# A change to a kernel

A Trainium2 kernel in raw Bass. Each change is traced through the code before it is run; then its result is given, and at the end why.

## The inputs

From the reference program:

~~~python
kernel_name = 'mk_seq_preln_d4_jaxref_r8_3e2077'
~~~

The reference program's inputs, by name, type and shape:

~~~text
L0_attn_x: float32 [16, 256, 128]
L0_attn_WQ: float32 [128, 128]
L0_attn_WK: float32 [128, 128]
L0_attn_WV: float32 [128, 128]
L0_attn_WO: float32 [128, 128]
L0_ffn_Wr: float32 [128, 8]
L0_ffn_br: float32 [8]
L0_ffn_W1: float32 [8, 128, 512]
L0_ffn_b1: float32 [8, 512]
L0_ffn_W2: float32 [8, 512, 128]
L0_ffn_b2: float32 [8, 128]
L1_attn_Wq: float32 [128, 128]
L1_attn_Wk: float32 [128, 128]
L1_attn_Wv: float32 [128, 128]
L1_attn_Wo: float32 [128, 128]
L1_ffn_g1: float32 [128]
L1_ffn_g2: float32 [128]
L1_ffn_Wq: float32 [128, 128]
L1_ffn_Wkc: float32 [32, 128]
L1_ffn_Wvc: float32 [32, 128]
L1_ffn_Wo: float32 [128, 128]
L1_ffn_Wr: float32 [8, 128]
L1_ffn_expert_bias: float32 [8]
L1_ffn_sW1: float32 [128, 128]
L1_ffn_sW2: float32 [128, 128]
L1_ffn_sW3: float32 [128, 128]
L1_ffn_eW1: float32 [8, 128, 128]
L1_ffn_eW2: float32 [8, 128, 128]
L1_ffn_eW3: float32 [8, 128, 128]
L2_attn_wqkv: float32 [128, 384]
L2_attn_wo: float32 [128, 128]
L2_ffn_n1_w: float32 [128]
L2_ffn_qkv_w: float32 [384, 128]
L2_ffn_o_w: float32 [128, 128]
L2_ffn_n2_w: float32 [128]
L2_ffn_gate_w: float32 [8, 128]
L2_ffn_up_w: float32 [512, 128]
L2_ffn_down_w: float32 [128, 512]
L3_attn_w_qkv: float32 [384, 128]
L3_attn_b_qkv: float32 [384]
L3_attn_w_out: float32 [128, 128]
L3_attn_b_out: float32 [128]
L3_ffn_qweights: int32 [6, 128, 128]
L3_ffn_scales: float32 [6, 128, 8]
L3_ffn_biases: float32 [6, 128]
L3_ffn_lora_a: float32 [6, 32, 128]
L3_ffn_lora_b: float32 [6, 128, 32]
L3_ffn_ln_gamma: float32 [3, 128]
L3_ffn_ln_beta: float32 [3, 128]
~~~

## The kernel

This version passes the check below. Parts that the changes do not touch are left out, as marked.

~~~python
from contextlib import ExitStack
import numpy as np
import concourse.bass as bass
from concourse import mybir
ALU = mybir.AluOpType
ACT = mybir.ActivationFunctionType
F32 = mybir.dt.float32
F32R = mybir.dt.float32r
BF16 = mybir.dt.bfloat16
U32 = mybir.dt.uint32
I32 = mybir.dt.int32
AX = mybir.AxisListType
P = 128
BATCH, SEQ = 16, 256
PAIR = 2
TOK = PAIR * SEQ
TILES = TOK // P
PASSES = BATCH // PAIR
HEADS, HD = 16, 8
GROUPS, QUAD = 4, 32
HPG = HEADS // GROUPS
V1 = HD + 1
V2 = 2 * V1
EXPERTS = 8
# ... lines 25 to 27 left out
MQH, MQD = 4, 32
MV1 = MQD + 1
BANKS = 4
# ... lines 31 to 38 left out
STAGES = {
# ... lines 40 to 53 left out
    "causal2": [("g", 1)] + HEADED,
    "mlp": [("g", 1), ("router", EXPERTS), ("up", FF0), ("down", FF0)],
    "arccos": [("q", P), ("k", P), ("v", P), ("o", P), ("bq", 1), ("bk", 1), ("bv", P), ("bo", 1)],
# ... lines 57 to 62 stand in the diff
        first, names = at, {}
        for name, width in parts:
            names[name] = (at, width)
# ... lines 66 to 68 left out
class Turn:
    def __init__(self, register, shift):
        self.register, self.shift = register, shift
    def count(self, per_pass, more):
        fixed = self.shift * per_pass + more
        return fixed if self.register is None else self.register * per_pass + fixed
class Signal:
    def __init__(self, sem, counts, ahead=0):
        self.sem, self.base, self.total, self.ahead = sem, {}, 0, ahead
        for stage in sorted(counts, key=ORDER.index):
            self.base[stage] = self.total
            self.total += counts[stage]
    def at(self, turn, stage, n=1):
        return turn.count(self.total, self.ahead + self.base[stage] + n)
    def before(self, turn):
        return turn.count(self.total, self.ahead)
ORDER = ["load", "causal0", "moe0", "causal1", "mqa", "moe1", "linear", "causal2", "mlp",
         "arccos", "qlora", "block0_in", "block0", "block1_in", "block1", "block2_in", "block2"]
CAUSAL = ("causal0", "causal1", "causal2")
# ... lines 88 to 106 stand in the diff
RESID = ["load", "causal0", "moe0", "causal1", "mqa", "moe1", "linear", "causal2", "mlp", "arccos",
         "block0_in", "block0", "block1_in", "block1", "block2_in", "block2"]
MROUNDS = PAIR * 3
MSETS = MROUNDS * 2
ESETS = PAIR * HPG
TRIOS = (3, 3, 2)
CSETS = GROUPS * len(TRIOS)
HEADW = SEQ + P
QSETS = PAIR * 2
UNITS = PAIR * 2
# ... lines 117 to 146 stand in the diff
    for half in halves:
        for _ in half:
            pass
# ... lines 150 to 206 stand in the diff
        self.part_hi = scratch[:, 6 * TOK:7 * TOK]
        self.parts = {s: [parts[:, j * TOK:(j + 1) * TOK] for j in range(HPG)] for s in HEADED_STAGES}
        self.parts["arccos"] = [] if self.front else [self.y[:], self.z[:], self.sq[:], self.cen[:]]
# ... lines 210 to 215 left out
        self.tmp = scratch[:, 4 * TOK:5 * TOK]
        self.gate = scratch[:, 5 * TOK:7 * TOK].rearrange("p (s t) -> p s t", s=2)
        self.lg, self.pr, self.t8, self.wtok = (sb(n, [P, TILES, EXPERTS]) for n in ("lg", "pr", "t8", "wtok"))
# ... lines 219 to 225 stand in the diff
        self.resid = signal("resid", {r: 1 for r in RESID}, ahead=1)
        self.norm_mean = signal("norm_mean", {n: 1 for n in centred})
        self.norm_sq = signal("norm_sq", {n: 1 for n in norms})
# ... lines 229 to 237 left out
        self.rect_ready = signal("rect_ready", {"linear": 4})
        self.q_ready = signal("q_ready", {s: 2 for s in HEADED_STAGES + ("arccos",)} | {"mqa": 1})
        self.k_ready = signal("k_ready", {s: 2 for s in HEADED_STAGES + ("arccos",)} | {"mqa": 1})
# ... lines 241 to 246 stand in the diff
        self.negm_ready = signal("negm_ready", {s: 1 for s in CAUSAL + ("mqa",)})
        self.score_ps = signal("score_ps", {s: CSETS for s in CAUSAL} | {"linear": 2 * ESETS, "mqa": QSETS, "arccos": 2 * UNITS})
# ... lines 249 to 295 left out
        return self.z if stage in ("mqa", "causal2") else self.x
def build(nc, x_dram, w_dram, qw_dram, out_dram):
    cols, width = columns()
    with ExitStack() as ctx:
        def sb(name, shape, dt=F32):
            return ctx.enter_context(nc.sbuf_tensor(name, shape, dt))
        def sem(name):
# ... lines 303 to 336 stand in the diff
            src, _, centred, _, _, gain = NORMS[n]
            yield
            if centred:
                yield
                pe.wait_ge(*source(h, turn, n))
                nc.tensor.matmul(h.ps[:, centre_bank(n), :], C("centre"), h.buf[src][:], start=True, stop=True)\
                    .then_inc(h.norm_mean.sem, 1)
# ... lines 344 to 350 stand in the diff
            src, _, centred, eps, _, _ = NORMS[n]
            yield
# ... lines 353 to 356 left out
            else:
                yield
                act.wait_ge(*source(h, turn, n))
                nc.scalar.activation(h.sq[:], h.buf[src][:], ACT.Square).then_inc(h.norm_sq.sem, 1)
# ... lines 361 to 364 left out
            if n in TWICE:
                nc.scalar.activation(h.cen[:], h.ps[:, 1, :], ACT.Ln, scale=RMS_SCALE, bias=C("eps56")).then_inc(h.norm_ln.sem, 1)
                nc.scalar.activation(h.sq[:], h.ps[:, 1, :], ACT.Ln, bias=C(eps)).then_inc(h.norm_ln.sem, 1)
# ... lines 368 to 370 left out
            else:
                nc.scalar.activation(h.sq[:], h.ps[:, 1, :], ACT.Ln, bias=C(eps)).then_inc(h.norm_ln.sem, 1)
# ... lines 373 to 375 left out
        def norm_dve(dve, h, turn, n):
            src, dst, centred, _, _, gain = NORMS[n]
            yield
# ... lines 379 to 389 stand in the diff
                centred_x = h.ps[:, centre_bank(n), :]
                nc.vector.scalar_tensor_tensor(out=h.buf[dst][:], in0=centred_x, scalar=W(gain, "g"), in1=h.cen[:],
# ... lines 392 to 395 left out
            elif centred:
                nc.vector.tensor_tensor(h.buf[dst][:], h.ps[:, centre_bank(n), :], h.sq[:], ALU.mult).then_inc(h.norm_out.sem, 1)
# ... lines 398 to 403 stand in the diff
            for t in range(TILES):
                last = nc.tensor.matmul(h.ps[:, bank, t * n:(t + 1) * n], h.xn[:, t * P:(t + 1) * P], w,
                                        start=True, stop=True)
# ... lines 407 to 413 stand in the diff
                    pe.wait_ge(h.norm_out.sem, h.norm_out.at(turn, s, 2))
                last = nc.tensor.matmul(h.ps[:, g, :], W(s, "q")[:, g * P:(g + 1) * P], h.xn[:], start=True, stop=True)
# ... lines 416 to 428 left out
        def high_act(act, ps, high, sign, done):
            nc.scalar.activation(high.bitcast(F32R), ps, ACT.Copy, scale=C(sign)).then_inc(done.sem, 1)
# ... lines 431 to 433 left out
        def headed_project_act(act, h, turn, s):
            for i, (ps_sig, sign, high) in enumerate(((h.q_ps, "q_sign", h.q_high), (h.k_ps, "k_sign", h.k_high))):
                yield
                for c in range(2):
                    two = slice(2 * c, 2 * c + 2)
                    yield
                    act.wait_ge(ps_sig.sem, ps_sig.at(turn, s, c + 1))
                    if s == "linear":
                        nc.scalar.activation(h.rect[:, two, :], h.ps[:, two, :], ACT.Relu).then_inc(h.rect_ready.sem, 1)
# ... lines 443 to 450 left out
            nc.scalar.activation(h.v18[:].rearrange("p t h (c d) -> p (t h) c d", c=2)[:, :, :, 0:HD],
                                 values.unsqueeze(2).broadcast_to([P, TILES * HEADS, 2, HD]), ACT.Copy).then_inc(h.v_ready.sem, 1)
# ... lines 453 to 458 left out
        def split_queries_dve(dve, h, turn, s, src):
            for c in range(2):
                two = slice(2 * c, 2 * c + 2)
# ... lines 462 to 464 left out
        def split_keys_dve(dve, h, turn, s, src):
            for c in range(2):
                two = slice(2 * c, 2 * c + 2)
# ... lines 468 to 470 left out
        def mset(m):
            b, part, js = m // 6, m // 2 % 3, slice(2 * (m % 2), 2 * (m % 2) + 2)
# ... lines 473 to 507 left out
        def max_dve(dve, h, turn, s):
            for m in range(MSETS):
# ... lines 510 to 515 stand in the diff
                                        AX.X, ALU.max, negate=True).then_inc(h.max_done.sem, 1)
            yield from max_end_dve(dve, h, turn, s, MSETS)
# ... lines 518 to 526 left out
        def trio(e):
            g, i = e // len(TRIOS), e % len(TRIOS)
            first = sum(TRIOS[:i])
# ... lines 530 to 606 left out
        def linear_pv_pe(pe, h, turn, s, e):
# ... lines 608 to 616 left out
            for g in range(GROUPS):
                hd = HPG * g + j
                out = h.ps[rows(g, V2), 3, b * SEQ:(b + 1) * SEQ]
                first, second = h.v18[:, 2 * b, hd, :], h.v18[:, 2 * b + 1, hd, :]
# ... lines 621 to 676 left out
        def heads_out_pe(pe, h, turn, s):
            yield
            pe.wait_ge(h.part_ready.sem, h.part_ready.at(turn, s, UNITS if s == "arccos" else HPG))
            for bank, pick, done in ((1, "den", h.den_ps), (0, "dense", h.yT_ps)):
                for j in range(HPG):
                    if s == "arccos":
                        part, chosen = h.parts[s][j], C(pick)[:, j * P:(j + 1) * P]
                    else:
                        part, chosen = h.split_parts[:, j * TOK:(j + 1) * TOK], picks[pick][:, j * P:(j + 1) * P]
                    last = nc.tensor.matmul(h.ps[:, bank, :], chosen, part, start=(j == 0), stop=(j == HPG - 1))
                last.then_inc(done.sem, 1)
            yield
            pe.wait_ge(h.yT_ready.sem, h.yT_ready.at(turn, s))
            nc.tensor.matmul(h.ps[:, 1, :], W(s, "o"), h.xn[:], start=True, stop=True).then_inc(h.o_ps.sem, 1)
        def heads_out_act(act, h, turn, s):
# ... lines 692 to 696 left out
            if s == "linear":
                nc.scalar.activation(recip, h.ps[:, 1, :], ACT.Ln, bias=C("lin_eps")).then_inc(h.den_ln.sem, 1)
# ... lines 699 to 703 left out
        def heads_out_dve(dve, h, turn, s):
# ... lines 705 to 707 left out
            nc.vector.tensor_tensor(h.xn[:], h.ps[:, 0, :], h.recip[s], ALU.mult).then_inc(h.yT_ready.sem, 1)
            yield from residual_dve(dve, h, turn, s)
        def residual_dve(dve, h, turn, s):
# ... lines 711 to 713 left out
            if s == "arccos":
                nc.vector.scalar_tensor_tensor(out=r[:], in0=h.ps[:, 1, :], scalar=W(s, "bo"), in1=r[:],
                                               op0=ALU.add, op1=ALU.add).then_inc(h.resid.sem, 1)
            else:
                nc.vector.tensor_tensor(r[:], r[:], h.ps[:, 1, :], ALU.add).then_inc(h.resid.sem, 1)
# ... lines 719 to 761 left out
        def mqa_out_pe(pe, h, turn, s):
# ... lines 763 to 769 left out
            nc.tensor.matmul(h.ps[:, 1, :], W(s, "o"), h.xn[:], start=True, stop=True).then_inc(h.o_ps.sem, 1)
        def mqa_out_act(act, h, turn, s):
            yield
            act.wait_ge(h.yT_ps.sem, h.yT_ps.at(turn, s))
# ... lines 774 to 780 stand in the diff
            values_pe(h, 2, W(s, "v"), MQD)
            for m in range(TILES):
# ... lines 783 to 857 left out
        def mqa_dve(dve, h, turn, s):
# ... lines 859 to 871 left out
                yield
                yield from mqa_norm_dve(dve, h, turn, s, b)
# ... lines 874 to 880 stand in the diff
            values_pe(h, 2, W(s, "v"), P)
            yield
            for i, (bank, square) in enumerate(((3, h.sq), (0, h.cen))):
                yield
                pe.wait_ge(h.arc_sq.sem, h.arc_sq.at(turn, s, i + 1))
                nc.tensor.matmul(h.ps[:, bank, :], C("blk8"), square[:], start=True, stop=True).then_inc(h.arc_norm_ps.sem, 1)
# ... lines 887 to 938 left out
        def arccos_act(act, h, turn, s):
# ... lines 940 to 956 left out
            for i, (sign, high) in enumerate((("q_sign", h.q_high), ("k_sign", h.k_high))):
                yield
                for c in range(2):
                    two = slice(2 * c, 2 * c + 2)
# ... lines 961 to 965 left out
            for u in range(UNITS):
                cosines = h.cosines[:, u % 2, :]
                for n, (func, scale, bias, in_table) in enumerate(steps):
# ... lines 969 to 975 left out
                    if bias is None:
                        nc.scalar.activation(cosines, cosines, func, scale=scale).then_inc(h.arc_pass.sem, 1)
                    else:
                        nc.scalar.activation(cosines, cosines, func, scale=scale, bias=C(bias)).then_inc(h.arc_pass.sem, 1)
            yield from heads_out_act(act, h, turn, s)
        def arccos_sums_dve(dve, h, turn, s, u):
            yield
            dve.wait_ge(h.arc_pass.sem, h.arc_pass.at(turn, s, ARC_STEPS * (u + 1)))
            for kt in range(2):
                nc.vector.tensor_reduce(
                    h.nsum[:, kt, :].rearrange("p (g2 j) -> p j g2", g2=2),
                    h.cosines[:, u % 2, kt * 4 * TOK:(kt + 1) * 4 * TOK].rearrange("p (j g2 q) -> p j g2 q", g2=2, q=SEQ),
                    AX.X, ALU.add).then_inc(h.nsum_step.sem, 1)
# ... lines 989 to 999 left out
        def arccos_dve(dve, h, turn, s):
            yield
            dve.wait_ge(h.v_ps.sem, h.v_ps.at(turn, s))
            nc.vector.tensor_tensor(h.v9[:, :, :, 0:HD].rearrange("p t h d -> p (t h) d"),
                                    h.ps[:, 2, :].rearrange("p (h d) -> p h d", d=HD),
                                    W(s, "bv").unsqueeze(1).broadcast_to([P, TILES, P])
                                    .rearrange("p t (h d) -> p t h d", d=HD), ALU.add).then_inc(h.v_ready.sem, 1)
# ... lines 1007 to 1039 left out
                if 0 < u <= UNITS:
                    yield
            yield from heads_out_dve(dve, h, turn, s)
# ... lines 1043 to 1049 stand in the diff
            last.then_inc(h.logits_ps.sem, 1)
            if s == "moe0":
                yield
# ... lines 1053 to 1075 left out
        def router_act(act, h, turn, s):
# ... lines 1077 to 1091 left out
            else:
                yield
                act.wait_ge(h.wbc_ps.sem, h.wbc_ps.at(turn, s))
                nc.scalar.activation(h.wbc[:, 0:BANKS, :], h.ps[:], ACT.Copy).then_inc(h.wbc_ready.sem, 1)
        def router_dve(dve, h, turn, s):
            n = 0
            def step(ins, then_max=False):
# ... lines 1099 to 1102 left out
                if then_max:
                    dve.sem_inc(wait_carrier)
# ... lines 1105 to 1114 left out
            nc.vector.tensor_tensor(lg[:], lg[:], s1[:].broadcast_to(full), ALU.add).then_inc(h.route_shift.sem, 1)
# ... lines 1116 to 1126 left out
            first, second = t8[:, :, 0:1], t8[:, :, 1:2]
# ... lines 1128 to 1166 left out
        def moe0_pe(pe, h, turn, s):
            yield from router_pe(pe, h, turn, s)
            w1, w2 = W(s, "w1"), W(s, "w2")
            for f in range(FSETS + 1):
# ... lines 1171 to 1181 left out
                if f > 0:
                    e, part = (f - 1) // 2, (f - 1) % 2
# ... lines 1184 to 1204 left out
        def moe0_dve(dve, h, turn, s):
            yield from router_dve(dve, h, turn, s)
            for e in range(EXPERTS):
# ... lines 1208 to 1214 left out
                nc.vector.scalar_tensor_tensor(out=h.tmp, in0=h.ps[:, 2 + e % 2, :], scalar=W(s, "b2")[:, e:e + 1],
                                               in1=h.wbc[:, e, :], op0=ALU.add, op1=ALU.mult).then_inc(h.ffn_taken.sem, 1)
# ... lines 1217 to 1219 left out
                nc.vector.tensor_tensor(h.x[:], h.x[:], h.tmp, ALU.add).then_inc(done.sem, 1)
# ... lines 1221 to 1249 left out
        def moe1_dve(dve, h, turn, s):
            yield from router_dve(dve, h, turn, s)
            for e in range(EXPERTS + 2):
# ... lines 1253 to 1262 left out
                if e > 0:
# ... lines 1264 to 1273 left out
                    yield
                    dve.wait_ge(h.ffn_taken.sem, h.ffn_taken.at(turn, s, f + 1))
# ... lines 1276 to 1283 stand in the diff
                yield
                if f > 0:
# ... lines 1286 to 1308 left out
        def mlp_dve(dve, h, turn, s):
# ... lines 1310 to 1316 left out
            nc.vector.tensor_tensor(h.z[:], h.z[:], h.tmp, ALU.add).then_inc(h.ffn_added.sem, 1)
            yield
            dve.wait_ge(h.ffn_added.sem, h.ffn_added.at(turn, s))
            nc.vector.tensor_tensor(h.x[:], h.x[:], h.z[:], ALU.add).then_inc(h.resid.sem, 1)
        def block_pe(pe, h, turn, s):
            i = int(s[-1])
            yield
            if i == 0:
                yield
                pe.wait_ge(h.norm_out.sem, h.norm_out.at(turn, "qlora"))
            else:
                pe.wait_ge(h.resid.sem, h.resid.at(turn, f"block{i - 1}"))
# ... lines 1329 to 1335 left out
        def block_act(act, h, turn, s):
# ... lines 1337 to 1342 left out
            nc.scalar.activation(h.sq[:], h.xn[:], ACT.Gelu, scale=W("qlora", "gamma")[:, i:i + 1],
                                 bias=W("qlora", "beta")[:, i:i + 1]).then_inc(h.gelu_ready.sem, 1)
        def block_dve(dve, h, turn, s):
# ... lines 1346 to 1349 left out
            nc.vector.tensor_scalar(h.y[:], h.ps[:, 2, :], bias[:, 2 * i:2 * i + 1], None, ALU.add).then_inc(h.resid.sem, 1)
# ... lines 1351 to 1354 left out
            nc.vector.scalar_tensor_tensor(out=out[:], in0=h.ps[:, 3, :], scalar=bias[:, 2 * i + 1:2 * i + 2],
                                           in1=h.z[:], op0=ALU.add, op1=ALU.add).then_inc(done.sem, 1)
            if i == 2:
                yield
                dve.wait_ge(h.lin_sum.sem, h.lin_sum.at(turn, s))
                nc.vector.tensor_tensor(h.z[:], h.x[:], h.y[:], ALU.add).then_inc(h.resid.sem, 1)
# ... lines 1361 to 1364 left out
            in_table[0] = name
        def run(eng, runs, stage_of, before_back=None):
# ... lines 1367 to 1431 stand in the diff
            pe.wait_ge(consts_ready, CONSTS)
            run(pe, PE_RUNS, {"norm": norm_pe, "causal": headed_pe, "linear": headed_pe, "mqa": mqa_pe, "moe0": moe0_pe,
                     "moe1": moe1_pe, "mlp": mlp_pe, "arccos": arccos_pe, "block": block_pe}, lora_pe)
        @block.scalar
        def _(act):
            act.wait_ge(loaded["const"], 16)
            act.wait_ge(consts_ready, CONSTS)
            run(act, ACT_RUNS, {"norm": norm_act, "causal": headed_act, "linear": headed_act, "mqa": mqa_act, "moe0": moe0_act,
# ... lines 1440 to 1446 stand in the diff
            dve.wait_ge(loaded["lora"], 16)
# ... lines 1448 to 1454 stand in the diff
            dve.wait_ge(loaded["const"], 16)
            dve.wait_ge(loaded["masks"], 16)
            nc.vector.tensor_copy(ident_bf[:], C("ident")).then_inc(consts_ready, 1)
            nc.vector.tensor_copy(mask_q[:], W("masks", "mask_q")).then_inc(consts_ready, 1)
            nc.vector.tensor_copy(before_bf[:], W("masks", "before")).then_inc(consts_ready, 1)
            nc.vector.tensor_copy(max_rows[:], C("max_rows")).then_inc(consts_ready, 1)
# ... lines 1461 to 1468 stand in the diff
    p = np.arange(P)
    head, dim = p // HD, p % HD
# ... lines 1471 to 1473 left out
    den = np.zeros((P, HPG, P), np.float32)
    for first in (0, V1):
        den[QUAD * (head // HPG) + first + HD, head % HPG, p] = 1.0
    dense = np.zeros((P, HPG, P), np.float32)
    for first in (0, V1):
# ... lines 1479 to 1487 left out
    return {"ident": np.eye(P, dtype=np.float32), "blk8": (head[:, None] == head[None, :]).astype(np.float32),
# ... lines 1489 to 1494 left out
            "iota": np.tile(np.arange(EXPERTS, dtype=np.float32), (P, 1)), "eps5": col(1e-5), "eps6": col(1e-6), "eps56": col(1e-11),
            "half": col(0.5), "one": col(1.0), "ln1024": col(np.log(1024.0)), "lin_eps": col(LIN_EPS), "den": den.reshape(P, -1), "dense": dense.reshape(P, -1)}
def _quadrants(w, rows_first):
    heads = w.reshape(P, HPG, GROUPS, HD).transpose(0, 2, 1, 3) if rows_first else w.reshape(P, GROUPS, HPG, HD)
    return np.tile(heads[:, :, :, None, :], (1, 1, 1, QUAD // HD, 1)).reshape(P, GROUPS * P)
# ... lines 1500 to 1506 left out
def kernel(**inputs):
# ... lines 1508 to 1516 left out
    both = {n: np.concatenate([a[f"L1_ffn_e{n}"], a[f"L1_ffn_s{n}"][None]], 0) for n in ("W1", "W2", "W3")}
    parts = {
# ... lines 1519 to 1524 left out
        "mqa": {"g": a["L1_ffn_g1"][:, None], "q": a["L1_ffn_Wq"].T, "k": np.tile(a["L1_ffn_Wkc"].T, (1, MQH)),
# ... lines 1526 to 1545 left out
    args.append(nc.dram_tensor("out_dram", (P, BATCH * SEQ), F32, kind="ExternalOutput").ap())
# ... lines 1547 to 1550 left out
~~~

## The check

Each version is built for the chip and then run in the instruction-level simulator with its race detector on. The run must end, and the outputs must be finite and agree with the reference within bounds. A version can fail by a data race, a semaphore race, a deadlock, NaN or inf, wrong values, a read of memory that it has not written, or a refusal by the build. The simulator fills memory that was never written with NaN and refuses most reads of bytes that still belong to an earlier tile.

## Change 1, to the kernel above

~~~diff
--- before.py
+++ after.py
@@ -57,6 +57,8 @@
     "qlora": [("bias", 6), ("gamma", 3), ("beta", 3)],
 }
 ONCE = ("masks", "lora")
+LOADS = {"const": ("const",), "masks": ("masks",), "first": ("causal0",), "moe0": ("moe0",), "front": ("causal1", "mqa", "moe1"),
+         "lora": ("lora",), "back": ("qlora", "linear"), "late": ("causal2", "mlp", "arccos")}
 def columns():
     out, at = {}, 0
     for stage, parts in STAGES.items():
@@ -88,19 +90,19 @@
 HEADED_STAGES = ("causal0", "causal1", "linear", "causal2")
 ATTENTION = HEADED_STAGES + ("mqa", "arccos")
 NORMS = {
-    "causal0": ("x", "xn", True, "eps5", ("resid", "load"), None),
-    "moe0": ("x", "xn", True, "eps5", ("resid", "causal0"), None),
-    "causal1": ("x", "xn", True, "eps5", ("resid", "moe0"), None),
-    "mqa": ("x", "xn", True, "eps5", ("resid", "causal1"), "mqa"),
-    "moe1": ("z", "xn", False, "eps6", ("resid", "mqa"), "moe1"),
-    "linear": ("x", "xn", True, "eps5", ("handed", "moe1"), None),
-    "causal2": ("x", "xn", True, "eps5", ("resid", "linear"), "causal2"),
-    "mlp": ("z", "xn", False, "eps6", ("resid", "causal2"), "mlp"),
-    "arccos": ("x", "xn", True, "eps5", ("resid", "mlp"), None),
-    "qlora": ("x", "z", True, "eps5", ("resid", "arccos"), None),
-    "block0": ("y", "xn", True, "eps5", ("resid", "block0_in"), None),
-    "block1": ("y", "xn", True, "eps5", ("resid", "block1_in"), None),
-    "block2": ("y", "xn", True, "eps5", ("resid", "block2_in"), None),
+    "causal0": ("x", "xn", True, "eps5", "load", None),
+    "moe0": ("x", "xn", True, "eps5", "causal0", None),
+    "causal1": ("x", "xn", True, "eps5", "moe0", None),
+    "mqa": ("x", "xn", True, "eps5", "causal1", "mqa"),
+    "moe1": ("z", "xn", False, "eps6", "mqa", "moe1"),
+    "linear": ("x", "xn", True, "eps5", "load", None),
+    "causal2": ("x", "xn", True, "eps5", "linear", "causal2"),
+    "mlp": ("z", "xn", False, "eps6", "causal2", "mlp"),
+    "arccos": ("x", "xn", True, "eps5", "mlp", None),
+    "qlora": ("x", "z", True, "eps5", "arccos", None),
+    "block0": ("y", "xn", True, "eps5", "block0_in", None),
+    "block1": ("y", "xn", True, "eps5", "block1_in", None),
+    "block2": ("y", "xn", True, "eps5", "block2_in", None),
 }
 TWICE = ("mqa", "causal2")
 RMS_SCALE = 1.0 + 1e-6
@@ -117,30 +119,19 @@
 UHEADS = HEADS // 2
 ARC_STEPS = 6
 FSETS = EXPERTS * 2
-PE_RUNS = (
-    1, 2, 1, 1, 1, 2, 2, 2, 2, 1, 2, 2, 2, 10, 1, 8, 1, 8, 1, 3, 3, 1, 2, 2, 2, 3, 2, 2, 1, 1, 1, 1, 1, 2, 2, 2,
-    1, 1, 1, 1, 1, 1, 1, 1, 1, 1, 1, 2, 2, 2, 1, 3, 2, 1, 2, 2, 1, 2, 1, 2, 1, 2, 1, 2, 2, 2, 1, 2, 1, 2, 2, 2,
-    1, 1, 1, 4, 1, 2, 2, 3, 1, 1, 2, 2, 2, 3, 1, 4, 1, 1, 1, 1, 2, 3, 1, 1, 2, 1, 1, 1, 2, 2, 1, 2, 2, 2, 1, 14,
-    3, 1, 2, 1, 2, 2, 1, 1, 1, 2, 2, 2, 1, 1, 1, 1, 4, 1, 2, 2, 2, 1, 1, 1, 5, 3, 2, 1, 1, 1, 4, 1, 70,
-)
-ACT_RUNS = (
-    1, 3, 2, 3, 3, 5, 3, 4, 2, 1, 1, 22, 2, 3, 2, 1, 2, 2, 14, 2, 2, 2, 2, 2, 1, 2, 2, 5, 2, 5, 2, 2, 3, 5, 2,
-    2, 3, 2, 1, 7, 2, 4, 7, 5, 4, 3, 4, 2, 4, 3, 4, 7, 5, 3, 3, 3, 4, 3, 12, 28, 15, 3, 2, 2, 3, 3, 4, 2, 1, 3,
-    1, 9, 2, 2, 2, 3, 2, 1, 72,
-)
-DVE_RUNS = (
-    1, 1, 1, 2, 2, 3, 3, 2, 3, 1, 4, 4, 2, 3, 2, 4, 4, 1, 4, 1, 4, 3, 4, 3, 2, 12, 2, 18, 2, 2, 2, 4, 4, 2, 3,
-    1, 2, 1, 1, 3, 2, 3, 2, 4, 2, 4, 2, 7, 2, 3, 1, 1, 1, 1, 1, 2, 1, 26, 2, 2, 3, 2, 2, 1, 1, 2, 5, 1, 4, 1, 4,
-    2, 10, 1, 5, 1, 1, 2, 2, 3, 74,
-)
+REGION = 62784
+PE_RUNS = {"fronts": (), "both": (0, 9999), "backs": ()}
+ACT_RUNS = {"fronts": (), "both": (0, 9999), "backs": ()}
+DVE_RUNS = {"fronts": (), "both": (0, 9999), "backs": ()}
 FRONT = [("norm", "causal0"), ("causal", "causal0"), ("norm", "moe0"), ("moe0", "moe0"), ("norm", "causal1"),
          ("causal", "causal1"), ("norm", "mqa"), ("mqa", "mqa"), ("norm", "moe1"), ("moe1", "moe1")]
 BACK = [("norm", "linear"), ("linear", "linear"), ("norm", "causal2"), ("causal", "causal2"),
         ("norm", "mlp"), ("mlp", "mlp"), ("norm", "arccos"), ("arccos", "arccos"), ("norm", "qlora"),
         ("block", "block0"), ("block", "block1"), ("block", "block2")]
 def weave(runs, halves):
-    for half in halves:
-        next(half)
+    if runs:
+        for half in halves:
+            next(half)
     for i, steps in enumerate(runs):
         for _ in range(steps):
             next(halves[i % 2], None)
@@ -150,57 +141,71 @@
 def in_turn(parts, turn, stage_of):
     for kind, name in parts:
         yield from stage_of[kind](turn, name)
+class Region:
+    def __init__(self, nc, ctx, name, size):
+        self.nc, self.ctx, self.name, self.size = nc, ctx, name, size
+        ctx.enter_context(nc.sbuf_tensor(f"{name}_region", [P, size // 4], F32))
+        self.base = nc.sbuf_base - size
+        self.v18 = ctx.enter_context(nc.sbuf_tensor(f"{name}_v18", [P, TILES, HEADS, V2], F32))
+        self.ps = ctx.enter_context(nc.psum_tensor(f"{name}_ps", [P, BANKS, 512], F32))
+        self.sems, self.spent = {}, {}
+    def sem(self, sig):
+        if sig not in self.sems:
+            self.sems[sig] = self.ctx.enter_context(self.nc.semaphore(f"{self.name}_{sig}"))
+        return self.sems[sig]
 class Half:
-    def __init__(self, nc, ctx, name, parts):
-        stages = {n for _, n in parts} | {f"block{i}_in" for i in range(3)} | {"load"}
-        self.front = parts is FRONT
+    def __init__(self, region, name, parts, passes):
+        nc = region.nc
+        stages = {n for _, n in parts} | {"load"}
+        self.front, self.region, self.passes = parts is FRONT, region, passes
         if not self.front:
-            stages -= {"load"}
-        else:
-            stages -= {f"block{i}_in" for i in range(3)}
+            stages |= {f"block{i}_in" for i in range(3)}
         norms = [n for kind, n in parts if kind == "norm"] + [n for kind, n in parts if kind == "block"]
-        def sb(buf, shape, dt=F32):
-            return ctx.enter_context(nc.sbuf_tensor(f"{name}_{buf}", shape, dt))
+        def sb(buf, shape, dt=F32, size=4):
+            out = nc.alloc_sbuf_tensor_at(f"{name}_{buf}", shape, dt, offset=region.base + used[0])
+            used[1] = used[0]
+            used[0] += -(-size * int(np.prod(shape[1:])) // 32) * 32
+            assert used[0] <= region.size, (name, buf, used[0])
+            return out
         def rounded(buf, shape, first=0):
-            return nc.alloc_sbuf_tensor_at(f"{name}_{buf}", shape, F32R, offset=last_at[0] + 4 * first)
-        def at_last(buf, shape):
-            out = sb(buf, shape)
-            last_at[0] = nc.sbuf_base - 4 * int(np.prod(shape[1:]))
-            return out
-        last_at = [0]
+            return nc.alloc_sbuf_tensor_at(f"{name}_{buf}", shape, F32R, offset=region.base + used[1] + 4 * first)
+        used = [0, 0]
         def signal(sig, counts, ahead=0):
             mine = {s: n for s, n in counts.items() if s in stages}
-            return Signal(ctx.enter_context(nc.semaphore(f"{name}_{sig}")), mine, ahead) if mine else None
-        self.ps = ctx.enter_context(nc.psum_tensor(f"{name}_ps", [P, BANKS, 512], F32))
+            if not mine:
+                return None
+            out = Signal(region.sem(sig), mine, region.spent.get(sig, ahead))
+            region.spent[sig] = out.ahead + passes * out.total
+            return out
+        self.ps = region.ps
         self.x = sb("x", [P, TOK])
         self.z = sb("z", [P, TOK])
         self.xn = sb("xn", [P, TOK])
         self.cen = sb("cen", [P, TOK])
         self.sq = sb("sq", [P, TOK])
-        self.qk = at_last("qk", [P, 2 * GROUPS, TOK])
+        self.qk = sb("qk", [P, 2 * GROUPS, TOK])
         qkr = rounded("qkr", [P, 2 * GROUPS, TOK])
         self.q4, self.k4 = self.qk[:, 0:GROUPS, :], self.qk[:, GROUPS:, :]
         self.q4r, self.k4r = qkr[:, 0:GROUPS, :], qkr[:, GROUPS:, :]
         self.wbc = self.qk
-        self.v18 = sb("v18", [P, TILES, HEADS, V2])
+        self.v18 = region.v18
         self.v9 = self.v18[:, :, :, 0:V1]
         if self.front:
             self.rden = sb("rden", [P, PAIR, 2 * MQH])
             self.v33 = sb("v33", [P, TILES, MV1])
             self.xin = sb("xin", [P, TOK])
             scratch = sb("scratch", [P, 7 * TOK])
-            parts = at_last("parts", [P, HPG * TOK])
+            parts = sb("parts", [P, HPG * TOK])
             self.split_parts = rounded("split_parts", [P, HPG * TOK])
             self.negm, self.maxTr = sb("negm", [P, TILES, P]), sb("maxTr", [P, TOK], F32R)
             self.ytok = scratch[:, 6 * TOK:7 * TOK].rearrange("p (t c) -> p t c", t=TILES)
         else:
             self.vs = sb("vs", [P, 2, UHEADS, V1])
             self.nsum = sb("nsum", [P, 2, UHEADS])
-            scratch = at_last("cosines", [P, 2 * 2 * UHEADS * SEQ])
+            scratch = sb("cosines", [P, 2 * 2 * UHEADS * SEQ])
             self.cosines = scratch[:, :].rearrange("p (u c) -> p u c", u=2)
             self.maxTr = rounded("maxTr", [P, TOK], 13 * TOK)
             self.split_parts = rounded("split_parts", [P, HPG * TOK], 8 * TOK)
-            self.scratch = scratch
             parts = scratch[:, 8 * TOK:12 * TOK]
             self.negm = scratch[:, 12 * TOK:13 * TOK].rearrange("p (t c) -> p t c", t=TILES)
             self.y = sb("y", [P, TOK])
@@ -219,7 +224,7 @@
         if self.front:
             self.ixf, self.oh1, self.oh2, self.ohs = (sb(n, [P, TILES, EXPERTS]) for n in ("ixf", "oh1", "oh2", "ohs"))
             self.ix = sb("ix", [P, TILES, EXPERTS], U32)
-            self.ohs_bf = sb("ohs_bf", [P, TILES, EXPERTS], BF16)
+            self.ohs_bf = sb("ohs_bf", [P, TILES, EXPERTS], BF16, 2)
         self.s1, self.s2, self.s3, self.s4 = (sb(n, [P, TILES, 1]) for n in ("s1", "s2", "s3", "s4"))
         self.buf = {"x": self.x, "z": self.z, "xn": self.xn, "y": None if self.front else self.y}
         centred = [n for n in norms if NORMS[n][2]]
@@ -241,6 +246,7 @@
         self.v_ready = signal("v_ready", {s: 1 for s in ATTENTION})
         self.max_ps = signal("max_ps", {s: MSETS for s in CAUSAL} | {"mqa": 2 * TILES})
         self.max_done = signal("max_done", {s: MSETS for s in CAUSAL} | {"mqa": 2 * TILES})
+        self.negm_clear = signal("negm_clear", {"causal2": 1})
         self.max_pair = signal("max_pair", {s: 1 for s in CAUSAL + ("mqa",)})
         self.negm_high = signal("negm_high", {s: 1 for s in CAUSAL + ("mqa",)})
         self.negm_ps = signal("negm_ps", {s: 1 for s in CAUSAL + ("mqa",)})
@@ -303,34 +309,47 @@
             return ctx.enter_context(nc.semaphore(name))
         skip = cols["const"][0]
         wts = sb("wts", [P, width - skip])
+        wts_base = nc.sbuf_base - 4 * (width - skip)
+        picks = {}
+        for n in ("den", "dense"):
+            first = cols["const"][2][n][0] - skip
+            picks[n] = nc.alloc_sbuf_tensor_at(f"picks_{n}", [P, HPG * P], F32R, offset=wts_base + 4 * first)
         weff = sb("weff", [P, 6 * P])
+        weff_int = nc.alloc_sbuf_tensor_at("weff_int", [P, 6 * P], I32, offset=nc.sbuf_base - 4 * 6 * P)
         ident_bf, mask_q, before_bf, ones_bf = (
             sb(n, [P, P], BF16) for n in ("ident_bf", "mask_q", "before_bf", "ones_bf"))
-        zero_bf = sb("zero_bf", [P, 1], BF16)
+        zero_bf, spare = sb("zero_bf", [P, 1], BF16), sb("spare", [P, 1])
         max_rows = sb("max_rows", [P, GROUPS], F32R)
-        picks = {n: sb(f"picks_{n}", [P, HPG * P], F32R) for n in ("den", "dense")}
-        front, back = Half(nc, ctx, "front", FRONT), Half(nc, ctx, "back", BACK)
-        once = back.scratch[:, 0:skip]
-        qint = back.scratch[:, skip:skip + 6 * P].bitcast(I32)
+        handed = [sb(f"handed{i}", [P, TOK]) for i in range(2)]
+        one, two = Region(nc, ctx, "one", REGION), Region(nc, ctx, "two", REGION)
+        one_front, two_front = Half(one, "front", FRONT, PASSES - 1), Half(two, "front2", FRONT, 1)
+        two_back, one_back = Half(two, "back", BACK, PASSES - 1), Half(one, "back2", BACK, 1)
+        def once_at(s):
+            first = cols["arccos" if s == "masks" else "causal2"][0] - skip
+            return wts[:, first:first + cols[s][1] - cols[s][0]]
         def W(stage, name):
             at, n = cols[stage][2][name]
-            return once[:, at:at + n] if stage in ONCE else wts[:, at - skip:at - skip + n]
+            if stage in ONCE:
+                return once_at(stage)[:, at - cols[stage][0]:at - cols[stage][0] + n]
+            return wts[:, at - skip:at - skip + n]
         def C(name):
             return W("const", name)
-        loaded = {s: sem(f"loaded_{s}") for s in STAGES}
+        loaded = {g: sem(f"loaded_{g}") for g in LOADS}
+        group = {s: g for g, stages in LOADS.items() for s in stages}
         qint_loaded = sem("qint_loaded")
         consts_ready = sem("consts_ready")
         wait_carrier = sem("wait_carrier")
         dequant_step = sem("dequant_step")
         lora_ps = sem("lora_ps")
         weff_ready = sem("weff_ready")
-        xin_loaded = sem("xin_loaded")
+        xin_loaded = {one_front: sem("xin_loaded"), two_front: sem("xin2_loaded")}
+        moved = sem("moved")
         out_stored = sem("out_stored")
+        def weights_of(s):
+            return loaded[group[s]], 16 * len(LOADS[group[s]])
         block = ctx.enter_context(nc.Block())
         def source(h, turn, n):
-            kind, after = NORMS[n][4]
-            sig = {"resid": h.resid, "handed": front.resid}[kind]
-            return sig.sem, sig.at(turn, after)
+            return h.resid.sem, h.resid.at(turn, NORMS[n][4])
         def centre_bank(n):
             return 3 if n in TWICE else 0
         def norm_pe(pe, h, turn, n):
@@ -344,7 +363,7 @@
             yield
             if gain:
                 yield
-                pe.wait_ge(loaded[gain], 16)
+                pe.wait_ge(*weights_of(gain))
             pe.wait_ge(h.norm_sq.sem, h.norm_sq.at(turn, n))
             nc.tensor.matmul(h.ps[:, 1, :], C("mean"), h.sq[:], start=True, stop=True).then_inc(h.norm_var.sem, 1)
         def norm_act(act, h, turn, n):
@@ -379,11 +398,13 @@
             if n == "causal0":
                 yield
                 dve.wait_ge(h.resid.sem, h.resid.before(turn))
-                dve.wait_ge(xin_loaded, turn.count(16, 16))
+                dve.wait_ge(xin_loaded[h], turn.count(16, 16))
                 nc.vector.tensor_copy(h.x[:], h.xin[:]).then_inc(h.resid.sem, 1)
-            if n == "causal2":
+            if n == "causal2" and h is two_back:
                 yield
                 dve.wait_ge(out_stored, turn.count(16, 16))
+            if n == "linear":
+                yield from take_over_dve(dve, h, turn)
             yield
             dve.wait_ge(h.norm_rstd.sem, h.norm_rstd.at(turn, n))
             if n in TWICE:
@@ -398,6 +419,21 @@
             else:
                 nc.vector.scalar_tensor_tensor(out=h.buf[dst][:], in0=h.buf[src][:], scalar=W(gain, "g"), in1=h.sq[:],
                                                op0=ALU.mult, op1=ALU.mult).then_inc(h.norm_out.sem, 1)
+        def take_over_dve(dve, h, turn):
+            yield
+            dve.wait_ge(h.resid.sem, h.resid.before(turn))
+            dve.wait_ge(two_front.resid.sem, two_front.resid.at(Turn(None, 0), "moe1"))
+            if h is one_back:
+                dve.wait_ge(one_front.resid.sem, one_front.resid.at(Turn(None, PASSES - 2), "moe1"))
+                nc.vector.tensor_copy(h.x[:], handed[1][:]).then_inc(h.resid.sem, 1)
+                return
+            dve.wait_ge(one_front.resid.sem, one_front.resid.at(turn, "moe1"))
+            dve.wait_ge(moved, turn.count(1, 1))
+            nc.vector.tensor_copy(h.x[:], handed[0][:]).then_inc(h.resid.sem, 1)
+            if turn.register is not None:
+                yield
+                dve.wait_ge(h.resid.sem, h.resid.at(turn, "load"))
+                nc.vector.tensor_copy(handed[0][:], handed[1][:]).then_inc(moved, 1)
         def rows(j, n):
             return slice(QUAD * j, QUAD * j + n)
         def values_pe(h, bank, w, n):
@@ -407,7 +443,7 @@
             last.then_inc(h.v_ps.sem, 1)
         def headed_project_pe(pe, h, turn, s):
             yield
-            pe.wait_ge(loaded[s], 16)
+            pe.wait_ge(*weights_of(s))
             pe.wait_ge(h.norm_out.sem, h.norm_out.at(turn, s))
             for g in range(GROUPS):
                 if g == centre_bank(s) and s in TWICE:
@@ -510,6 +546,9 @@
                 yield
                 b, qt, keys, g0, ng, js = mset(m)
                 yield
+                if m == 0 and not h.front:
+                    nc.vector.memset(h.negm[:], 0.0).then_inc(h.negm_clear.sem, 1)
+                    dve.wait_ge(h.negm_clear.sem, h.negm_clear.at(turn, s))
                 dve.wait_ge(h.max_ps.sem, h.max_ps.at(turn, s, m + 1))
                 into = max_columns(h, slice(2 * b + qt, 2 * b + qt + 1), 0)[:, 0, js, g0:g0 + ng]
                 nc.vector.tensor_reduce(into, h.ps[:, js, :].rearrange("p j (g k) -> p j g k", k=keys),
@@ -774,7 +813,7 @@
             nc.scalar.activation(h.xn[:], h.ps[:, 0, :], ACT.Copy).then_inc(h.yT_ready.sem, 1)
         def mqa_pe(pe, h, turn, s):
             yield
-            pe.wait_ge(loaded[s], 16)
+            pe.wait_ge(*weights_of(s))
             pe.wait_ge(h.norm_out.sem, h.norm_out.at(turn, s))
             nc.tensor.matmul(h.ps[:, 0, :], W(s, "q"), h.xn[:], start=True, stop=True).then_inc(h.q_ps.sem, 1)
             nc.tensor.matmul(h.ps[:, 1, :], W(s, "k"), h.xn[:], start=True, stop=True).then_inc(h.k_ps.sem, 1)
@@ -874,7 +913,7 @@
             yield from residual_dve(dve, h, turn, s)
         def arccos_pe(pe, h, turn, s):
             yield
-            pe.wait_ge(loaded[s], 16)
+            pe.wait_ge(*weights_of(s))
             pe.wait_ge(h.norm_out.sem, h.norm_out.at(turn, s))
             nc.tensor.matmul(h.ps[:, 0, :], W(s, "q"), h.xn[:], start=True, stop=True).then_inc(h.q_ps.sem, 1)
             nc.tensor.matmul(h.ps[:, 1, :], W(s, "k"), h.xn[:], start=True, stop=True).then_inc(h.k_ps.sem, 1)
@@ -1043,7 +1082,7 @@
         def router_pe(pe, h, turn, s):
             yield
             pe.wait_ge(h.norm_out.sem, h.norm_out.at(turn, s))
-            pe.wait_ge(loaded[s], 16)
+            pe.wait_ge(*weights_of(s))
             for t in range(TILES):
                 last = nc.tensor.matmul(h.ps[:, 0, t * EXPERTS:(t + 1) * EXPERTS], h.xn[:, t * P:(t + 1) * P],
                                         W(s, "router"), start=True, stop=True)
@@ -1276,8 +1315,10 @@
                     nc.vector.tensor_tensor(h.z[:], h.z[:], h.tmp, ALU.add).then_inc(h.ffn_added.sem, 1)
             yield
             dve.wait_ge(h.ffn_added.sem, h.ffn_added.at(turn, s, EXPERTS + 1))
-            dve.wait_ge(back.resid.sem, back.resid.before(turn))
-            nc.vector.tensor_tensor(back.x[:], h.x[:], h.z[:], ALU.add).then_inc(h.resid.sem, 1)
+            into = handed[0] if h is one_front and turn.register is None else handed[1]
+            if turn.register is not None:
+                dve.wait_ge(moved, turn.count(1, 1))
+            nc.vector.tensor_tensor(into[:], h.x[:], h.z[:], ALU.add).then_inc(h.resid.sem, 1)
         def mlp_pe(pe, h, turn, s):
             yield from router_pe(pe, h, turn, s)
             for f in range(3):
@@ -1367,65 +1408,70 @@
             def half(h, parts, turn):
                 return in_turn(parts, turn, {kind: lambda t, s, f=f: f(eng, h, t, s) for kind, f in stage_of.items()})
             table(None)
-            weave((), [half(front, FRONT, Turn(None, 0))])
+            weave(runs["fronts"], [half(one_front, FRONT, Turn(None, 0)), half(two_front, FRONT, Turn(None, 0))])
             table(None)
             if before_back:
                 before_back(eng)
-            with eng.Fori(0, PASSES - 1) as i:
-                weave(runs, [half(front, FRONT, Turn(i, 1)), half(back, BACK, Turn(i, 0))])
+            with eng.Fori(0, PASSES - 2) as i:
+                weave(runs["both"], [half(one_front, FRONT, Turn(i, 1)), half(two_back, BACK, Turn(i, 0))])
             table(None)
-            weave((), [half(back, BACK, Turn(None, PASSES - 1))])
+            weave(runs["backs"], [half(two_back, BACK, Turn(None, PASSES - 2)), half(one_back, BACK, Turn(None, 0))])
         @block.sync
         def _(sp):
             def load(s):
                 first, end, _ = cols[s]
-                into = once[:, first:end] if s in ONCE else wts[:, first - skip:end - skip]
-                sp.dma_start(into, w_dram[:, first:end]).then_inc(loaded[s], 16)
+                into = once_at(s) if s in ONCE else wts[:, first - skip:end - skip]
+                sp.dma_start(into, w_dram[:, first:end]).then_inc(loaded[group[s]], 16)
             def load_x(p, tokens):
                 if not isinstance(p, Turn):
                     p = Turn(None, p)
-                sp.wait_ge(front.resid.sem, front.resid.at(p, "load"))
+                sp.wait_ge(one_front.resid.sem, one_front.resid.at(p, "load"))
                 sp.sem_inc(wait_carrier)
-                sp.dma_start(front.xin[:], x_dram[:, tokens]).then_inc(xin_loaded, 16)
-            def store(p, tokens):
-                sp.wait_ge(back.resid.sem, back.resid.at(p, "block2"))
+                sp.dma_start(one_front.xin[:], x_dram[:, tokens]).then_inc(xin_loaded[one_front], 16)
+            def store(h, p, tokens):
+                sp.wait_ge(h.resid.sem, h.resid.at(p, "block2"))
                 sp.sem_inc(wait_carrier)
-                sp.dma_start(out_dram[:, tokens], back.z[:]).then_inc(out_stored, 16)
+                sp.dma_start(out_dram[:, tokens], h.z[:]).then_inc(out_stored, 16)
             load("const")
             load("masks")
-            sp.dma_start(front.xin[:], x_dram[:, 0:TOK]).then_inc(xin_loaded, 16)
+            sp.dma_start(one_front.xin[:], x_dram[:, 0:TOK]).then_inc(xin_loaded[one_front], 16)
+            sp.dma_start(two_front.xin[:], x_dram[:, TOK:2 * TOK]).then_inc(xin_loaded[two_front], 16)
             for s in ("causal0", "moe0", "causal1", "mqa", "moe1"):
                 load(s)
-            load_x(0, slice(TOK, 2 * TOK))
+            load_x(0, slice(2 * TOK, 3 * TOK))
             load("lora")
-            sp.dma_start(qint, qw_dram).then_inc(qint_loaded, 16)
-            for s in ("qlora", "linear", "causal2", "mlp", "arccos"):
+            sp.dma_start(weff_int[:], qw_dram).then_inc(qint_loaded, 16)
+            for s in ("qlora", "linear"):
                 load(s)
-            with sp.Fori(0, PASSES - 2) as i:
-                load_x(Turn(i, 1), bass.ds(i * TOK + 2 * TOK, TOK))
-                store(Turn(i, 0), bass.ds(i * TOK, TOK))
-            for p in range(PASSES - 2, PASSES):
-                store(Turn(None, p), slice(p * TOK, (p + 1) * TOK))
+            sp.wait_ge(weff_ready, 1)
+            sp.sem_inc(wait_carrier)
+            for s in ("causal2", "mlp", "arccos"):
+                load(s)
+            with sp.Fori(0, PASSES - 3) as i:
+                load_x(Turn(i, 1), bass.ds(i * TOK + 3 * TOK, TOK))
+                store(two_back, Turn(i, 0), bass.ds(i * TOK, TOK))
+            for p in range(PASSES - 3, PASSES - 1):
+                store(two_back, Turn(None, p), slice(p * TOK, (p + 1) * TOK))
+            store(one_back, Turn(None, 0), slice((PASSES - 1) * TOK, PASSES * TOK))
             sp.wait_ge(out_stored, (PASSES + 1) * 16)
         @block.gpsimd
         def _(pool):
-            nc.gpsimd.memset(front.v18[:], 1.0).then_inc(consts_ready, 1)
-            nc.gpsimd.memset(back.v18[:], 1.0).then_inc(consts_ready, 1)
+            for h in (one_front, two_front):
+                nc.gpsimd.memset(h.v18[:], 1.0).then_inc(consts_ready, 1)
+                nc.gpsimd.memset(h.negm[:], 0.0).then_inc(consts_ready, 1)
+                nc.gpsimd.memset(h.v33[:], 1.0).then_inc(consts_ready, 1)
             nc.gpsimd.memset(zero_bf[:], 0.0).then_inc(consts_ready, 1)
-            nc.gpsimd.memset(front.negm[:], 0.0).then_inc(consts_ready, 1)
-            nc.gpsimd.memset(back.negm, 0.0).then_inc(consts_ready, 1)
-            nc.gpsimd.memset(front.v33[:], 1.0).then_inc(consts_ready, 1)
-            nc.gpsimd.memset(back.z[:], 0.0).then_inc(out_stored, 16)
-        CONSTS = 13
+            nc.gpsimd.memset(spare[:], 0.0).then_inc(out_stored, 16)
+        CONSTS = 14
         def lora_pe(pe):
             pe.wait_ge(loaded["lora"], 16)
             for i in range(6):
-                last = nc.tensor.matmul(back.ps[:, i // 4, i % 4 * P:(i % 4 + 1) * P],
+                last = nc.tensor.matmul(two_back.ps[:, i // 4, i % 4 * P:(i % 4 + 1) * P],
                                         W("lora", "la")[0:RANK, i * P:(i + 1) * P],
                                         W("lora", "lb")[0:RANK, i * P:(i + 1) * P], start=True, stop=True)
             last.then_inc(lora_ps, 1)
             pe.wait_ge(weff_ready, 1)
-            pe.wait_ge(loaded["qlora"], 16)
+            pe.wait_ge(*weights_of("qlora"))
         @block.tensor
         def _(pe):
             pe.wait_ge(loaded["const"], 16)
@@ -1440,7 +1486,7 @@
                       "moe1": moe1_act, "mlp": mlp_act, "arccos": arccos_act, "block": block_act})
         def dequant_dve(dve):
             dve.wait_ge(qint_loaded, 16)
-            nc.vector.tensor_copy(weff[:], qint).then_inc(dequant_step, 1)
+            nc.vector.tensor_copy(weff[:], weff_int[:]).then_inc(dequant_step, 1)
             dve.wait_ge(dequant_step, 1)
             nc.vector.tensor_scalar(weff[:], weff[:], 1.0 / 7.5, -1.0, ALU.mult, ALU.add).then_inc(dequant_step, 1)
             dve.wait_ge(dequant_step, 2)
@@ -1448,7 +1494,7 @@
             nc.vector.tensor_tensor(weff[:], weff[:], W("lora", "scale"), ALU.mult).then_inc(dequant_step, 1)
             dve.wait_ge(dequant_step, 3)
             dve.wait_ge(lora_ps, 1)
-            nc.vector.tensor_tensor(weff[:], weff[:], back.ps[:, 0:2, :].rearrange("p a b -> p (a b)")[:, 0:6 * P], ALU.add)\
+            nc.vector.tensor_tensor(weff[:], weff[:], two_back.ps[:, 0:2, :].rearrange("p a b -> p (a b)")[:, 0:6 * P], ALU.add)\
                 .then_inc(weff_ready, 1)
         @block.vector
         def _(dve):
@@ -1461,8 +1507,9 @@
             nc.vector.tensor_copy(ones_bf[:], W("masks", "ones")).then_inc(consts_ready, 1)
             for name in picks:
                 nc.vector.tensor_copy(picks[name][:], C(name)).then_inc(consts_ready, 1)
-            nc.vector.memset(front.x[:], 0.0).then_inc(front.resid.sem, 1)
-            nc.vector.memset(back.x[:], 0.0).then_inc(back.resid.sem, 1)
+            for h in (one_front, two_front):
+                nc.vector.memset(h.x[:], 0.0).then_inc(h.resid.sem, 1)
+            nc.vector.memset(handed[1][:], 0.0).then_inc(moved, 1)
             run(dve, DVE_RUNS, {"norm": norm_dve, "causal": headed_dve, "linear": headed_dve, "mqa": mqa_dve, "moe0": moe0_dve,
                       "moe1": moe1_dve, "mlp": mlp_dve, "arccos": arccos_dve, "block": block_dve}, dequant_dve)
 def _constants():
~~~

### Trace

**1. Hunks, in order.**
- `LOADS`: seven stage semaphores become groups. `NORMS`: sources become `h.resid` stages; linear reads "load".
- `REGION = 62784`; run tables become `()` or `(0, 9999)`; `weave` skips the opening `next` for empty runs.
- `Region`: one SBUF block, one v18, one 4-bank PSUM tensor and shared semaphores. `Half` places buffers by offset inside it.
- `negm_clear` is added; ohs_bf passes size 2.
- `build`: `picks` alias the const columns, `weff_int` aliases weff, plus `spare`, `handed[0..1]`, four halves, `once_at` overlays, `moved`, and two xin semaphores.
- `norm_dve` and `take_over_dve`; weights waits; negm memset in `max_dve`; moe1 writes `handed`.
- `run`, the SP program, the Pool memsets, CONSTS 14, lora on `two_back.ps`, initial memsets.

**2. Weave.** With `()`, one_front drains, then two_front, in the same order on PE, ACT and DVE. With `(0, 9999)`, both halves take one `next`; the printed norm bodies yield before issuing anything. Back then drains, then front. No engine has a different order, so no cycle comes from it.

**3. Pass counts.** one_front runs once in the prologue and `PASSES - 2` = 6 times in the loop, 7 in total. two_front runs 1, two_back 6 + 1 = 7, one_back 1. These equal the `passes` arguments.

**4. Resid values.** Front counts load, causal0, moe0, causal1, mqa, moe1 = 6, ahead 1.
- Region one: after seven passes 1 + 42 = 43. `one_back.resid.before` is 43, and its "load" is 44.
- Region two: after two_front, 7; two_back starts at ahead 7.
- Each region gets one initial increment, from `for h in (one_front, two_front)`. `region.spent` carries the same arithmetic for every other signal. Front is built before back in each region.

**5. Handing over.** `moved` starts at 1 from the memset of handed[1].
- Prologue: block 0 to handed[0], block 1 to handed[1].
- Back turn 0: waits moved 1, copies handed[0] to x (load inc), waits that, copies handed[1] to handed[0], moved 2. Front Turn(0,1) waits `count(1,1)` = 0+1+1 = 2, then writes block 2 to handed[1].
- Back turn 3: waits moved 4 and one_front pass 3; takes block 3, moves block 4; front waits 5.
- Back turn 5: moves block 6, moved 7; front turn 6 writes block 7.
- Back turn 6 (register None): waits 7, takes block 6. one_back waits pass 6 of one_front and takes handed[1], block 7. Values and order are right.

**6. Does two_front overwrite handed[1] while its memset may be running?** It has no `moved` wait. Both are on VectorE, whose queue the Trainium skill's PSUM page calls strict FIFO. Between them VectorE waits many times on its own later results, for instance `h.ffn_added`, so the older memset is complete.

**7. SP program.** xin pass 1 is block 2; the loop i = 0..4 loads block i+3 for pass i+2, last block 7. `load_x(Turn(i,1))` waits for front pass i+1 "load", after back turn i.
- Late weights wait for `weff_ready`, which needs lora and qint, both issued earlier. Back turn 0 needs the late weights, and `load_x(Turn(0,1))` comes after them. No cycle.
- Stores: turn t of two_back waits out_stored 16t+16; spare gives 16, each store 16. Turn 5 needs store 4, issued after front pass 5's load in iteration 4. Turn 6 needs store 5, outside the loop. End: 16 + 8·16 = 144 = `(PASSES + 1) * 16`.
- one_back's z is in region one with no store pending, so skipping the wait is harmless.

**8. Grouped loads.** Waits are for the full sum: front 48, back 32, late 48, singles 16. No partial value of a shared group is waited for.

**9. Overlays in wts.** masks lie at arccos's columns, lora from causal2's.
- Reads of masks are VectorE copies that raise consts_ready. PE waits for 14, then issues lora matmuls, lora_ps, VectorE, weff_ready, SP. That orders them before the arccos load.
- Can lora reach the masks columns? The widths are partly left out. If it does, SP loads lora only after `one_front.resid` "load", raised by a VectorE copy queued behind the mask copies, in FIFO.
- la and lb are read before lora_ps, scale before dequant_step 3; both precede weff_ready.

**10. Constants.** Pool: 2·3 + 1 = 7. VectorE: five copies plus two picks = 7. Sum 14.

**11. Aliases in place.** `picks` use `sbuf_base - 4 * (width - skip)`, which is exact if the allocator adds no padding after wts. Width and padding in `columns` are left out, so an offset error cannot be shown. The copy reads and writes the same 4-byte addresses, so the 2-port split does no harm. `weff_int` is 3072 bytes, a multiple of 32; the conversion is also address for address, after `qint_loaded`.

**12. Region space.** Back: five token buffers 10240, qk 16384, vs 576, nsum 64, cosines 32768, y 2048, four router tensors 512, s1–s4 128: 62720 of 62784. Front: 57248 in printed tensors. Any left-out tensor must fit the last 64 bytes in back; the figure looks fitted, but that cannot be closed. Outside wts: two regions with v18 134784, handed 4096, weff 3072, bf16 1024, small 96. The width of wts is left out, so no total.

**13. Region reuse.** Front and back buffers overlap. The back's PE starts at the resid "load" wait, ACT follows the PE, and VectorE takes over only after the front's moe1 increment, which depends on the last FFN matmul. v18 ones survive because v_ready writes only 0:HD of each half.

**14. negm in back.** It lies in cosines, at 12·TOK. The VectorE memset runs at causal2 m == 0, and `negm_clear` is waited for before the first reduce. ARC users of the previous pass have ended, because resid chains through block2. Removing the Pool memset therefore leaves no unwritten reads.

**15. lora in shared PSUM.** Previously back.ps was idle here; now `two_back.ps` banks 0 and 1 are two_front's. lora_pe waits only for `loaded["lora"]`. Can ACT or VectorE still read bank 0 or 1 for moe1? The last down matmul needs the hidden product, so gate and up reads are over. The remaining reader is VectorE on the last two down banks. With the same plan the access is in banks 2 and 3 and nothing collides. VectorE reads lora's result after lora_ps, and PE waits for weff_ready before bank 0 is reused.

**16. Weighing.** Counts, handovers and loads close. The riskiest new access is the lora matmul into banks shared with two_front; the hidden-product dependency closes it for gate and up, and moe0's `2 + e % 2` suggests it for down. Next come the wts alignment and SBUF space, neither shown to fail. The forecast is a pass, with a PSUM race as the main alternative.

Verdict before the run: it passes the check (chance of passing: 66 in 100).

### Result

The version read memory that it had not written, or went out of bounds.

~~~text
RuntimeError: Attempt to read data for sbuf tensor wts (id: 6) accessed memory that's potentially conflicting with
  - picks_den_49 (line 316, 
~~~

## Trying a fix

The message, cut after "line 316", says that a read through `wts` touched bytes that belong to `picks_den`. The change places `picks_den` and `picks_dense` on the const columns of `wts`. After `load("const")`, `nc.vector.tensor_copy(picks[name][:], C(name))` rewrites those columns under the new names. Headed stages then read `picks[pick]`, but `heads_out_pe` for "arccos" still takes `C(pick)`, a `wts` view, first with "den". That is likely the refused read; step 11 looked only at addresses inside the copy. The `alloc_sbuf_tensor_at` line set it off. The arccos read has to go through the tensor that wrote the bytes, viewed as F32 like its moving operand. This covers "dense" too and keeps the saved space; separate picks would not. `weff` is rewritten before it is read, so it has no such slip.

~~~diff
--- before.py
+++ after.py
@@ -720,5 +720,5 @@
                 for j in range(HPG):
                     if s == "arccos":
-                        part, chosen = h.parts[s][j], C(pick)[:, j * P:(j + 1) * P]
+                        part, chosen = h.parts[s][j], picks[pick][:, j * P:(j + 1) * P].bitcast(F32)
                     else:
                         part, chosen = h.split_parts[:, j * TOK:(j + 1) * TOK], picks[pick][:, j * P:(j + 1) * P]
~~~

After the two copies, no printed line reads den or dense through `wts`, and `consts_ready` already orders the copies before PE. The picks hold zeros and ones, so the rounded bytes viewed as F32 give the same products; counts and space stay unchanged. Two risks remain: padding after `wts` would shift `wts_base` and make a copy itself the refused read, and the early stop may hide a later fault in the shared regions. A pass is likelier than not. Chance of passing: 70 in 100.

The patched version passed the check.

The pass confirms that the arccos read of `C(pick)` was the refused one, which the try called likely. No chip ran it. PE reads the same bytes as before, so only the check is quieted; the saved space stays. "step 11 looked only at addresses inside the copy" is false: it also weighed padding after `wts`. That `dense` holds zeros and ones guesses at left-out lines.

## Why change 1 failed

The rule, borne out by the run, is that most reads through one name of bytes last written under another are refused. Before the change `picks` were separate `sb` tensors, so `C(pick)` kept its own bytes. The copy is ordered before every PE read by `pe.wait_ge(consts_ready, CONSTS)`. The code therefore points to an objection of the checker only; no chip run shows it.

The trace in hindsight. Step 11 went wrong by what it left out. It rightly said "The copy reads and writes the same 4-byte addresses, so the 2-port split does no harm", weighed padding, and asked nothing about later readers. Listing every later use of `C("den")` and `C("dense")` would have led to the arccos branch of `heads_out_pe`, which is printed. Its else branch uses `picks[pick]`, so the two names stand side by side. The check had announced a refusal by ownership, for bytes that "still belong to an earlier tile"; the question of whose bytes these are had to be asked of the aliases too.

Step 16 ranked the lora matmul into shared banks first and the wts alignment and SBUF space next, and never mentioned ownership. Step 1 also miscounted: `LOADS` merges eight stage semaphores into three groups, not seven, which had no part in the failure. Step 15 leaned on "With the same plan" for moe1's banks, whose lines are left out; the patched version keeps that access, and the simulator raised nothing there. The byte sums of step 12 (62720, 57248 and 134784) and the semaphore counts of steps 4, 5, 7 and 10 hold on recounting.

To carry over. When a buffer becomes an alias over bytes of another tensor, list every read of the shared bytes, under either name, and ask under which name they were last written. This simulator refuses most reads under one name of bytes last written under the other, even where the bytes are right and ordered.
